# A change to a kernel

A Trainium2 kernel in Tile for eight cores. Each change is traced through the code before it is run; then its result is given, and at the end why.

## The reference

~~~python
import numpy as np
import jax
import jax.numpy as jnp
def _softmax(x, axis=-1):
    return jax.nn.softmax(x, axis=axis)
def _gelu(x):
    return jax.nn.gelu(x, approximate=True)
def _silu(x):
    return jax.nn.silu(x)
def _sigmoid(x):
    return jax.nn.sigmoid(x)
def _layernorm(x, axis=-1, eps=1e-5):
    m = jnp.mean(x, axis=axis, keepdims=True)
    v = jnp.var(x, axis=axis, keepdims=True)
    return (x - m) / jnp.sqrt(v + eps)
def _scatter_add(tgt, idx, src, axis=0):
    return tgt.at[idx].add(src)
def _segment_sum(src, seg, n):
    return jax.ops.segment_sum(src, seg, n)
kernel_name = 'mk_conv_seq_d1_conv_nchw512_abba49'
def setup_float32(seed: int = 0):
    np.random.seed(seed)
    _w = jnp.asarray
    def _rec_inputs():
        import jax
        import jax.numpy as jnp
        _gk = jax.random.key(0)
        x = 7.22e-05 + 1 * jax.random.normal(jax.random.fold_in(_gk, 1), (16, 512, 32, 32), jnp.float32)
        return x
    x = _rec_inputs()
    def _L0_conv_setup():
        import jax, jax.numpy as jnp
        import numpy as np
        import math
        B, C, H, W = (16, 512, 32, 32)
        GROUPS = 32
        EPS = 1e-05
        def group_norm(x, w, b):
            Bx, Cx, Hx, Wx = x.shape
            xg = x.reshape(Bx, GROUPS, Cx // GROUPS, Hx, Wx)
            mean = xg.mean(axis=(2, 3, 4), keepdims=True)
            var = xg.var(axis=(2, 3, 4), keepdims=True)
            xg = (xg - mean) * jax.lax.rsqrt(var + EPS)
            xn = xg.reshape(Bx, Cx, Hx, Wx)
            return xn * w[None, :, None, None] + b[None, :, None, None]
        key = jax.random.key(0)
        ks = jax.random.split(key, 4)
        x = jax.random.normal(ks[0], (B, C, H, W), dtype=jnp.float32)
        gn_w = jnp.ones((C,), dtype=jnp.float32)
        gn_b = jnp.zeros((C,), dtype=jnp.float32)
        qkv_w = jax.random.normal(ks[1], (3 * C, C), dtype=jnp.float32) * (1.0 / math.sqrt(C))
        qkv_b = jnp.zeros((3 * C,), dtype=jnp.float32)
        out_w = jax.random.normal(ks[2], (C, C), dtype=jnp.float32) * (1.0 / math.sqrt(C))
        out_b = jnp.zeros((C,), dtype=jnp.float32)
        return {'x': x, 'gn_w': gn_w, 'gn_b': gn_b, 'qkv_w': qkv_w, 'qkv_b': qkv_b, 'out_w': out_w, 'out_b': out_b}
    _L0_conv_all = _L0_conv_setup()
    _L0_conv_in = {k: v for k, v in _L0_conv_all.items() if k in ('gn_w', 'gn_b', 'qkv_w', 'qkv_b', 'out_w', 'out_b', )}
    del _L0_conv_all
    return {
        "x": x,
        "L0_conv_gn_w": _L0_conv_in["gn_w"],
        "L0_conv_gn_b": _L0_conv_in["gn_b"],
        "L0_conv_qkv_w": _L0_conv_in["qkv_w"],
        "L0_conv_qkv_b": _L0_conv_in["qkv_b"],
        "L0_conv_out_w": _L0_conv_in["out_w"],
        "L0_conv_out_b": _L0_conv_in["out_b"],
    }
def reference_float32(x, L0_conv_gn_w, L0_conv_gn_b, L0_conv_qkv_w, L0_conv_qkv_b, L0_conv_out_w, L0_conv_out_b):
    import jax
    import jax.numpy as jnp
    def _L0_conv_ref(x, gn_w, gn_b, qkv_w, qkv_b, out_w, out_b):
        import jax, jax.numpy as jnp
        import numpy as np
        import math
        B, C, H, W = (16, 512, 32, 32)
        GROUPS = 32
        EPS = 1e-05
        def group_norm(x, w, b):
            Bx, Cx, Hx, Wx = x.shape
            xg = x.reshape(Bx, GROUPS, Cx // GROUPS, Hx, Wx)
            mean = xg.mean(axis=(2, 3, 4), keepdims=True)
            var = xg.var(axis=(2, 3, 4), keepdims=True)
            xg = (xg - mean) * jax.lax.rsqrt(var + EPS)
            xn = xg.reshape(Bx, Cx, Hx, Wx)
            return xn * w[None, :, None, None] + b[None, :, None, None]
        Bx, Cx, Hx, Wx = x.shape
        N = Hx * Wx
        h = group_norm(x, gn_w, gn_b)
        hf = h.reshape(Bx, Cx, N)
        qkv = jnp.einsum('oc,bcn->bon', qkv_w, hf) + qkv_b[None, :, None]
        q, k, v = jnp.split(qkv, 3, axis=1)
        q = q.transpose(0, 2, 1)
        v = v.transpose(0, 2, 1)
        scale = 1.0 / math.sqrt(Cx)
        attn = jnp.einsum('bnc,bcm->bnm', q, k) * scale
        attn = jax.nn.softmax(attn, axis=-1)
        o = jnp.einsum('bnm,bmc->bnc', attn, v)
        o = o.transpose(0, 2, 1)
        o = jnp.einsum('oc,bcn->bon', out_w, o) + out_b[None, :, None]
        return x + o.reshape(Bx, Cx, Hx, Wx)
    def _gn(v, G=32, eps=1e-5):
        B_, C_, H_, W_ = v.shape
        g = v.reshape(B_, G, C_ // G, H_, W_)
        m = jnp.mean(g, axis=(2, 3, 4), keepdims=True)
        s = jnp.var(g, axis=(2, 3, 4), keepdims=True)
        return ((g - m) / jnp.sqrt(s + eps)).reshape(v.shape)
    def _ln_c(v, eps=1e-6):
        m = jnp.mean(v, axis=1, keepdims=True)
        s = jnp.var(v, axis=1, keepdims=True)
        return (v - m) / jnp.sqrt(s + eps)
    def _ln_t(v, eps=1e-5):
        m = jnp.mean(v, axis=-1, keepdims=True)
        s = jnp.var(v, axis=-1, keepdims=True)
        return (v - m) / jnp.sqrt(s + eps)
    def _to_tokens(v):
        B_, C_, H_, W_ = v.shape
        return v.reshape(B_, C_, H_ * W_).transpose(0, 2, 1)
    def _from_tokens(t, like):
        B_, C_, H_, W_ = like.shape
        return t.transpose(0, 2, 1).reshape(B_, C_, H_, W_)
    x = _L0_conv_ref(x, L0_conv_gn_w, L0_conv_gn_b, L0_conv_qkv_w, L0_conv_qkv_b, L0_conv_out_w, L0_conv_out_b)
    return x
_drawn_inputs = setup_float32
def setup_float32(seed=0):
    import zlib
    import numpy as np
    out = dict(_drawn_inputs(seed))
    spreads = {'L0_conv_gn_w': (1.0, 0.6),
     'L0_conv_gn_b': (0.0, 0.1),
     'L0_conv_qkv_b': (0.0, 0.1),
     'L0_conv_out_b': (0.0, 0.1)}
    factors = {}
    for name, (base, spread) in spreads.items():
        noise = np.random.default_rng([zlib.crc32(name.encode()), seed]).standard_normal(out[name].shape)
        drawn = base * np.exp(spread * noise) if base else spread * noise
        out[name] = jnp.asarray(drawn.astype(out[name].dtype))
    for name, factor in factors.items():
        out[name] = (out[name] * factor).astype(out[name].dtype)
    return out
def setup_inputs():
    return {k: jnp.asarray(v).astype(jnp.bfloat16) for k, v in setup_float32(0).items()}
def reference(**inputs):
    out = reference_float32(**{k: v.astype(jnp.float32) for k, v in inputs.items()})
    return jax.tree.map(lambda v: v.astype(jnp.bfloat16), out)
~~~

## The kernel

This version passes the check below.

~~~python
import math
import concourse.bass as bass
import concourse.tile as tile
from concourse import mybir
from concourse.libnrt import get_dma_mask_from_physical, logical_to_physical_core_id
BF = mybir.dt.bfloat16
F32 = mybir.dt.float32
I32 = mybir.dt.int32
ACT = mybir.ActivationFunctionType
ALU = mybir.AluOpType
AX = mybir.AxisListType
ET = mybir.EngineType
P = 128
C = 512
N = 1024
KT = 4
NT = 8
EPS = 1e-5
SCALE = 1.0 / math.sqrt(512.0)
SUM_LO = 1e-18
SUM_HI = 1e18
def input_shard_spec():
    return {"x": (("core_a", "core_b", "hbm"), None, None, None)}
def kernel(tc, ins, outs):
    nc = tc.nc
    x, gn_w, gn_b = ins["x"], ins["L0_conv_gn_w"], ins["L0_conv_gn_b"]
    qkv_w, qkv_b = ins["L0_conv_qkv_w"], ins["L0_conv_qkv_b"]
    out_w, out_b = ins["L0_conv_out_w"], ins["L0_conv_out_b"]
    out = outs[0]
    groups = [list(range(8))]
    out_v = out[:, :, :, :].rearrange("(r t) c h w -> t r c (h w)", t=2)
    mm = nc.tensor.matmul
    rounds = [(0, ct, 0, N) for ct in range(KT)] + [(1, ct, hf * 512, 512) for hf in range(2) for ct in range(KT)]
    with (
        tc.sbuf_pool(name="const", bufs=1) as cp,
        tc.sbuf_pool(name="work", bufs=1) as wp,
        tc.sbuf_pool(name="tmp", bufs=3) as tp,
        tc.sbuf_pool(name="small", bufs=4) as sp,
        tc.psum_pool(name="pS", bufs=4) as ps_s,
        tc.psum_pool(name="pA", bufs=4) as ps_acc,
        tc.tile_pool(name="dram", bufs=1, space=bass.MemoryType.DRAM) as dp,
    ):
        land_d = dp.tile([4, 8, P, N], BF, name="land_d", addr_space="Local")
        land_s = cp.tile([P, 8, 7, 512], BF, name="land_s")
        def land(r, rank):
            return land_d[r, rank] if r < 4 else land_s[:, r - 4, rank - 1, :]
        def acc():
            return ps_acc.tile([P, 512], F32, name="acc")
        def sps():
            return ps_s.tile([P, 512], F32, name="S")
        wq = cp.tile([P, KT, C], BF, name="wq")
        wk = cp.tile([P, KT, C], BF, name="wk")
        wv = cp.tile([P, KT, C], BF, name="wv")
        wo = cp.tile([P, KT, C], BF, name="wo")
        xs = [cp.tile([P, KT, N], BF, name=f"x{b}") for b in range(2)]
        x_d = [x[b].rearrange("(k p) h w -> p k (h w)", p=P) for b in range(2)]
        gw = cp.tile([P, KT], BF, name="gw")
        gb = cp.tile([P, KT], BF, name="gb")
        bq = cp.tile([P, KT], BF, name="bq")
        bv = cp.tile([P, KT], BF, name="bv")
        bo = cp.tile([P, KT], BF, name="bo")
        nc.gpsimd.dma_start(gw[:], gn_w[:].rearrange("(k p) -> p k", p=P))
        nc.gpsimd.dma_start(gb[:], gn_b[:].rearrange("(k p) -> p k", p=P))
        nc.gpsimd.dma_start(bq[:], qkv_b[0:C].rearrange("(k p) -> p k", p=P))
        nc.gpsimd.dma_start(bv[:], qkv_b[2 * C : 3 * C].rearrange("(k p) -> p k", p=P))
        nc.gpsimd.dma_start(bo[:], out_b[:].rearrange("(k p) -> p k", p=P))
        with tc.manual_schedule(engines={ET.SP, ET.Activation}):
            for k in range(KT):
                (nc.sync if k % 2 == 0 else nc.scalar).dma_start(xs[0][:, k, :], x_d[0][:, k, :])
            for k2 in range(2):
                lo, hi = 2 * k2, 2 * k2 + 2
                nc.sync.dma_start(wq[:, lo:hi, :], qkv_w[lo * P : hi * P, :].rearrange("(k p) c -> p k c", p=P))
                nc.scalar.dma_start(wk[:, lo:hi, :], qkv_w[C + lo * P : C + hi * P, :].rearrange("(k p) c -> p k c", p=P))
            nc.sync.dma_start(xs[1][:], x_d[1])
            nc.sync.dma_start(wo[:], out_w[:, :].rearrange("(k p) c -> p k c", p=P))
            nc.sync.dma_start(wv[:], qkv_w[2 * C : 3 * C, :].rearrange("(k p) c -> p k c", p=P))
        ident = cp.tile([P, P], BF, name="ident")
        nc.gpsimd.memset(ident[:], 0.0)
        nc.gpsimd.affine_select(
            out=ident[:], in_=ident[:], compare_op=ALU.not_equal, fill=1.0,
            base=0, pattern=[[-1, P]], channel_multiplier=1,
        )
        ones = cp.tile([P, P], BF, name="ones")
        nc.gpsimd.memset(ones[:], 1.0)
        gavg = cp.tile([P, P], F32, name="gavg")
        nc.gpsimd.memset(gavg[:], 1.0 / 16.0)
        g3 = gavg[:].rearrange("p (g j) -> p g j", j=16)
        nc.gpsimd.affine_select(
            out=g3, in_=g3, compare_op=ALU.is_ge, fill=0.0,
            base=0, pattern=[[-16, 8], [0, 16]], channel_multiplier=1,
        )
        nc.gpsimd.affine_select(
            out=g3, in_=g3, compare_op=ALU.is_ge, fill=0.0,
            base=15, pattern=[[16, 8], [0, 16]], channel_multiplier=-1,
        )
        hs = [cp.tile([P, KT, N], BF, name=f"h{b}") for b in range(2)]
        def gn_stats(b, k):
            st = sp.tile([P, 2, 6], F32, name="bst")
            for i in range(2):
                nc.vector.bn_stats(st[:, i, :], xs[b][:, k, i * 512 : (i + 1) * 512])
            sq = sp.tile([P, 4], F32, name="sq")
            nc.vector.bn_aggr(sq[:, 0:2], st[:].rearrange("p a s -> p (a s)"))
            nc.vector.tensor_tensor(sq[:, 2:3], sq[:, 0:1], sq[:, 0:1], ALU.mult)
            return sq
        def gn_apply(b, k, sq):
            pg = acc()
            mm(pg[:, 0:3], gavg[:], sq[:, 0:3], start=True, stop=True)
            gm = sp.tile([P, 4], F32, name="gm")
            nc.vector.tensor_copy(gm[:, 0:3], pg[:, 0:3])
            var = sp.tile([P, 4], F32, name="var")
            nc.vector.scalar_tensor_tensor(var[:, 0:1], gm[:, 0:1], gm[:, 0:1], gm[:, 2:3], ALU.mult, ALU.subtract)
            nc.vector.scalar_tensor_tensor(var[:, 1:2], gm[:, 1:2], EPS, var[:, 0:1], ALU.add, ALU.subtract)
            nc.scalar.activation(var[:, 2:3], var[:, 1:2], ACT.Ln)
            nc.scalar.activation(var[:, 3:4], var[:, 2:3], ACT.Exp, scale=-0.5)
            ad = sp.tile([P, 2], F32, name="ad")
            nc.vector.tensor_tensor(ad[:, 0:1], var[:, 3:4], gw[:, k : k + 1], ALU.mult)
            nc.vector.scalar_tensor_tensor(ad[:, 1:2], gm[:, 0:1], ad[:, 0:1], gb[:, k : k + 1], ALU.mult, ALU.subtract)
            nc.vector.tensor_scalar(hs[b][:, k, :], xs[b][:, k, :], ad[:, 0:1], ad[:, 1:2], ALU.mult, ALU.subtract)
        msb = cp.tile([P, KT, C], BF, name="msb")
        kb = cp.tile([P, KT], F32, name="kb")
        wot = cp.tile([P, KT, C], BF, name="wot")
        wpt = cp.tile([P, KT, C], BF, name="wpt")
        ob = cp.tile([P, KT], F32, name="ob")
        def prep_m():
            pms = [sps() for _ in range(KT)]
            for k in range(KT):
                for j in range(KT):
                    mm(pms[j][:], wq[:, k, j * P : (j + 1) * P], wk[:, k, :], start=k == 0, stop=k == KT - 1)
            for j in range(KT):
                (nc.scalar.copy if j % 2 else nc.vector.tensor_copy)(msb[:, j, :], pms[j][:])
            pk = acc()
            for j in range(KT):
                for k in range(KT):
                    mm(pk[:, j : j + 1], wk[:, k, j * P : (j + 1) * P], bq[:, k : k + 1], start=k == 0, stop=k == KT - 1)
            nc.vector.tensor_copy(kb[:], pk[:, 0:KT])
        def prep_out():
            for j in range(KT):
                pt = acc()
                for i in range(KT):
                    mm(pt[:, i * P : (i + 1) * P], wo[:, i, j * P : (j + 1) * P], ident[:], start=True, stop=True)
                nc.scalar.copy(wot[:, j, :], pt[:])
            for j in range(KT):
                pm = acc()
                for k in range(KT):
                    mm(pm[:], wv[:, k, j * P : (j + 1) * P], wot[:, k, :], start=k == 0, stop=k == KT - 1)
                nc.scalar.copy(wpt[:, j, :], pm[:])
            pk = acc()
            for j in range(KT):
                for k in range(KT):
                    mm(pk[:, j : j + 1], wot[:, k, j * P : (j + 1) * P], bv[:, k : k + 1], start=k == 0, stop=k == KT - 1)
            nc.vector.tensor_tensor(ob[:], pk[:, 0:KT], bo[:], ALU.add)
        t_t = [wp.tile([P, KT, N], BF, name="t", bufs=2) for b in range(2)]
        v_t = [wp.tile([P, NT, C], BF, name="v") for b in range(2)]
        at_t = [[wp.tile([P, NT, 512], BF, name=f"at{hf}") for hf in range(2)] for b in range(2)]
        rr_t = [[wp.tile([P, 512], F32, name=f"rr{hf}") for hf in range(2)] for b in range(2)]
        def t_proj(b):
            for hf in range(2):
                pts = [acc() for _ in range(KT)]
                order = [(k, j) for k in range(KT) for j in range(KT)] if (b == 0 and hf == 0) else [(k, j) for j in range(KT) for k in range(KT)]
                for k, j in order:
                    mm(pts[j][:], msb[:, k, j * P : (j + 1) * P], hs[b][:, k, hf * 512 : (hf + 1) * 512], start=k == 0, stop=k == KT - 1)
                for j in range(KT):
                    nc.scalar.activation(t_t[b][:, j, hf * 512 : (hf + 1) * 512], pts[j][:], ACT.Identity, bias=kb[:, j : j + 1])
        def v_proj(b):
            for i in range(NT):
                pv = acc()
                for k in range(KT):
                    mm(pv[:], hs[b][:, k, i * P : (i + 1) * P], wpt[:, k, :], start=k == 0, stop=k == KT - 1)
                nc.scalar.copy(v_t[b][:, i, :], pv[:])
        def scores(b, hf):
            at = at_t[b][hf]
            sums = []
            for i in range(NT):
                pS = sps()
                for k in range(KT):
                    mm(pS[:], hs[b][:, k, i * P : (i + 1) * P], t_t[b][:, k, hf * 512 : (hf + 1) * 512], start=k == 0, stop=k == KT - 1)
                nc.scalar.activation(at[:, i, :], pS[:], ACT.Exp, scale=SCALE)
                if i % 2:
                    s = tp.tile([P, 512], BF, name="s1")
                    nc.vector.tensor_tensor(s[:], at[:, i - 1, :], at[:, i, :], ALU.add)
                    sums.append(s)
                if i % 4 == 3:
                    s = tp.tile([P, 512], BF, name="s2")
                    nc.vector.tensor_tensor(s[:], sums[-2][:], sums[-1][:], ALU.add)
                    sums[-2:] = [s]
            s = tp.tile([P, 512], BF, name="s3")
            nc.vector.tensor_tensor(s[:], sums[0][:], sums[1][:], ALU.add)
            return s
        def row_sums(b, hf, s):
            ps = acc()
            mm(ps[:], ones[:], s[:], start=True, stop=True)
            lg = tp.tile([P, 512], F32, name="lg")
            nc.scalar.activation(lg[:], ps[:], ACT.Ln)
            nc.scalar.activation(rr_t[b][hf][:], lg[:], ACT.Exp, scale=-1.0)
        def guard(b, ss):
            nb = 4 * len(ss)
            pf = acc()
            for q, (hf, s) in enumerate(ss):
                for j in range(4):
                    mm(pf[:, q * 4 + j : q * 4 + j + 1], s[:, j * P : (j + 1) * P], ones[:, 0:1], start=True, stop=True)
            c1 = sp.tile([P, 8], F32, name="c1")
            nc.vector.tensor_scalar(c1[:, 0:nb], pf[:, 0:nb], SUM_HI, SUM_LO, ALU.min, ALU.max)
            bad = sp.tile([P, 8], BF, name="bad")
            nc.vector.tensor_tensor(bad[:, 0:nb], c1[:, 0:nb], pf[:, 0:nb], ALU.not_equal)
            return bad, nb
        def guard_count(bad, nb):
            pc = acc()
            mm(pc[0:nb, 0:1], bad[:, 0:nb], ones[:, 0:1], start=True, stop=True)
            cnt = sp.tile([8, 1], BF, name="cnt")
            nc.vector.tensor_copy(cnt[0:nb, :], pc[0:nb, 0:1])
            mm(pc[0:1, 8:9], cnt[0:nb, :], ones[0:nb, 0:1], start=True, stop=True)
            fl = sp.tile([1, 1], I32, name="fl")
            nc.vector.tensor_copy(fl[:], pc[0:1, 8:9])
            return nc.values_load(fl[:], engines=[ET.PE, ET.Activation, ET.DVE], min_val=0, max_val=1 << 20, skip_runtime_bounds_check_because="only compared with zero")
        def safe_softmax(b, hf):
            at = at_t[b][hf]
            nc.vector.memset(rr_t[b][hf][:], 1.0)
            for i in range(4):
                n0 = hf * 512 + i * P
                pS = [sps() for _ in range(2)]
                mx = sp.tile([P, 8], F32, name="mx")
                for mh in range(2):
                    for k in range(KT):
                        mm(pS[mh][:], t_t[b][:, k, n0 : n0 + P], hs[b][:, k, mh * 512 : (mh + 1) * 512], start=k == 0, stop=k == KT - 1)
                    nc.vector.reduce_max(mx[:, mh : mh + 1], pS[mh][:], axis=AX.X)
                nc.vector.tensor_tensor(mx[:, 2:3], mx[:, 0:1], mx[:, 1:2], ALU.max)
                nc.vector.tensor_scalar(mx[:, 3:4], mx[:, 2:3], -SCALE, None, ALU.mult)
                ab = sp.tile([P, N], BF, name="ab", bufs=1)
                for mh in range(2):
                    nc.scalar.activation(ab[:, mh * 512 : (mh + 1) * 512], pS[mh][:], ACT.Exp, bias=mx[:, 3:4], scale=SCALE, accum_out=mx[:, 4 + mh : 5 + mh])
                nc.vector.tensor_tensor(mx[:, 6:7], mx[:, 4:5], mx[:, 5:6], ALU.add)
                nc.vector.reciprocal(mx[:, 7:8], mx[:, 6:7])
                dg = sp.tile([P, P], BF, name="dg", bufs=1)
                nc.vector.tensor_scalar(dg[:], ident[:], mx[:, 7:8], None, ALU.mult)
                for q in range(2):
                    pt = acc()
                    for j in range(4):
                        mb = q * 4 + j
                        mm(pt[:, j * P : (j + 1) * P], ab[:, mb * P : (mb + 1) * P], dg[:], start=True, stop=True)
                    nc.vector.tensor_copy(at[:, q * 4 : (q + 1) * 4, i * P : (i + 1) * P], pt[:].rearrange("p (j n) -> p j n", j=4))
        def n_arrive(r):
            root = logical_to_physical_core_id(0)
            return sum(
                bin(get_dma_mask_from_physical(logical_to_physical_core_id(s), root)).count("1")
                for s in range(1, 8)
            )
        def flush(cc, r):
            b, ct, n0, nl = rounds[r]
            src = land_d[r, 1:8] if r < 4 else land_s[:, r - 4, :, :]
            cc.wait_inc(cc.sems[r], n_arrive(r), acquire=[src])
            dst = out_v[b, 1:8, ct * P : (ct + 1) * P, n0 : n0 + nl]
            if r >= 4:
                dst = dst.rearrange("r c n -> c r n")
            nc.sync.dma_start(dst, src)
        def send(cc, r, o):
            b, ct, n0, nl = rounds[r]
            for arm in tc.SwitchCoreId([ET.Pool, ET.SP], n=128):
                rank = arm.logical % 8
                root = logical_to_physical_core_id(arm.logical - rank)
                if rank == 0:
                    cc.wait_entry_barrier(synchronizes=[land_d[0]])
                    nc.sync.dma_start(out_v[b, 0, ct * P : (ct + 1) * P, n0 : n0 + nl], o[:])
                    if r > 0:
                        flush(cc, r - 1)
                    if r == len(rounds) - 1:
                        flush(cc, r)
                else:
                    cc.remote_dma(
                        land(r, rank), o[:], remote_sem=cc.sems[r],
                        pid=root % 8, routing_id=arm.pa.rid,
                        dma_engine_mask=get_dma_mask_from_physical(arm.pa.phys, root),
                    )
        def av(b, ct, hf, o_ap):
            po = acc()
            for k in range(NT):
                mm(po[:], v_t[b][:, k, ct * P : (ct + 1) * P], at_t[b][hf][:, k, :], start=k == 0, stop=k == NT - 1)
            tm = tp.tile([P, 512], F32, name="tm")
            nc.vector.tensor_tensor(tm[:], po[:], rr_t[b][hf][:], ALU.mult)
            nc.vector.scalar_tensor_tensor(o_ap, tm[:], ob[:, ct : ct + 1], xs[b][:, ct, hf * 512 : (hf + 1) * 512], ALU.add, ALU.add)
        with (
            tc.collective(replica_groups=groups, shared_outs=[land_d[:], land_s[:]], sems=len(rounds)) as cc,
            tc.manual_schedule(engines={ET.PE}),
        ):
            prep_m()
            sq0 = [gn_stats(0, k) for k in range(KT)]
            for k in range(KT):
                gn_apply(0, k, sq0[k])
            t_proj(0)
            s0 = [scores(0, hf) for hf in range(2)]
            sq1 = [gn_stats(1, k) for k in range(KT)]
            prep_out()
            for hf in range(2):
                row_sums(0, hf, s0[hf])
            bad = guard(0, list(enumerate(s0)))
            v_proj(0)
            for k in range(KT):
                gn_apply(1, k, sq1[k])
            rv = guard_count(*bad)
            t_proj(1)
            with tc.If(rv > 0):
                for hf in range(2):
                    safe_softmax(0, hf)
            for ct in range(KT):
                o = cp.tile([P, N], BF, name=f"o0_{ct}")
                for hf in range(2):
                    av(0, ct, hf, o[:, hf * 512 : (hf + 1) * 512])
                send(cc, ct, o)
            s1 = scores(1, 0)
            v_proj(1)
            row_sums(1, 0, s1)
            bad = guard(1, [(0, s1)])
            rv = guard_count(*bad)
            def out1(hf, ct):
                o = cp.tile([P, 512], BF, name=f"o1_{hf}_{ct}")
                av(1, ct, hf, o[:])
                send(cc, 4 + hf * 4 + ct, o)
            with tc.If(rv > 0):
                safe_softmax(1, 0)
            out1(0, 0)
            out1(0, 1)
            s1 = scores(1, 1)
            out1(0, 2)
            row_sums(1, 1, s1)
            bad = guard(1, [(1, s1)])
            rv = guard_count(*bad)
            out1(0, 3)
            with tc.If(rv > 0):
                safe_softmax(1, 1)
            for ct in range(KT):
                out1(1, ct)
~~~

## The check

Each version is built for the chip and then run in the instruction-level simulator with its race detector on. The run must end, and the outputs must be finite and agree with the reference within bounds. A version can fail by a data race, a semaphore race, a deadlock, NaN or inf, wrong values, a read of memory that it has not written, or a refusal by the build. The simulator fills memory that was never written with NaN and refuses most reads of bytes that still belong to an earlier tile. Tile gives a tile its slot at its first write; tiles of one tag take their slots in the order in which the code first writes them, while other ready work may be reordered; a deadlock over slots is found when the kernel is built. The race detector takes semaphore waits and drains, with what follows from them, as order. Queue order serves between TensorE's matmuls and transposes, except in the row-tile case below; on another engine it does not order a compute instruction's write after an earlier compute instruction's read, whatever the distance. It also counts as data races, when nothing orders them, two engines on one PSUM bank and 32-partition quadrant, reads included; two matmuls from different row tiles of one tiling mode into one bank and quadrant; and two Pool instructions in which different Q7 cores both read or both write the same 16 partitions, the cores being counted from each operand's start partition. A wait on an engine's compute instruction covers its earlier compute instructions. Most reads of SBUF or PSUM bytes last written under another tensor's name are refused, padding included.

## Change 1, to the kernel above

~~~diff
--- before.py
+++ after.py
@@ -19,8 +19,10 @@
 SCALE = 1.0 / math.sqrt(512.0)
 SUM_LO = 1e-18
 SUM_HI = 1e18
+SEGS = [[(0, 512), (512, 512)], [(0, 512), (512, 256), (768, 256)]]
 def input_shard_spec():
-    return {"x": (("core_a", "core_b", "hbm"), None, None, None)}
+    axes = ("core_a", "core_b", "hbm")
+    return {"x": (axes, None, None, None), "L0_conv_out_w": (axes, None)}
 def kernel(tc, ins, outs):
     nc = tc.nc
     x, gn_w, gn_b = ins["x"], ins["L0_conv_gn_w"], ins["L0_conv_gn_b"]
@@ -30,7 +32,9 @@
     groups = [list(range(8))]
     out_v = out[:, :, :, :].rearrange("(r t) c h w -> t r c (h w)", t=2)
     mm = nc.tensor.matmul
-    rounds = [(0, ct, 0, N) for ct in range(KT)] + [(1, ct, hf * 512, 512) for hf in range(2) for ct in range(KT)]
+    rounds = [(0, ct, 0, N) for ct in range(KT)]
+    rounds += [(1, ct, n0, nl) for n0, nl in SEGS[1] for ct in range(KT)]
+    NR = len(rounds)
     with (
         tc.sbuf_pool(name="const", bufs=1) as cp,
         tc.sbuf_pool(name="work", bufs=1) as wp,
@@ -41,9 +45,11 @@
         tc.tile_pool(name="dram", bufs=1, space=bass.MemoryType.DRAM) as dp,
     ):
         land_d = dp.tile([4, 8, P, N], BF, name="land_d", addr_space="Local")
-        land_s = cp.tile([P, 8, 7, 512], BF, name="land_s")
+        land_s = cp.tile([P, KT, 7, N], BF, name="land_s")
+        wall = cp.tile([P, 8, 258], BF, name="wall")
         def land(r, rank):
-            return land_d[r, rank] if r < 4 else land_s[:, r - 4, rank - 1, :]
+            b, ct, n0, nl = rounds[r]
+            return land_d[ct, rank] if b == 0 else land_s[:, ct, rank - 1, n0 : n0 + nl]
         def acc():
             return ps_acc.tile([P, 512], F32, name="acc")
         def sps():
@@ -51,29 +57,27 @@
         wq = cp.tile([P, KT, C], BF, name="wq")
         wk = cp.tile([P, KT, C], BF, name="wk")
         wv = cp.tile([P, KT, C], BF, name="wv")
-        wo = cp.tile([P, KT, C], BF, name="wo")
+        wor = cp.tile([64, C], BF, name="wor")
         xs = [cp.tile([P, KT, N], BF, name=f"x{b}") for b in range(2)]
         x_d = [x[b].rearrange("(k p) h w -> p k (h w)", p=P) for b in range(2)]
-        gw = cp.tile([P, KT], BF, name="gw")
-        gb = cp.tile([P, KT], BF, name="gb")
-        bq = cp.tile([P, KT], BF, name="bq")
-        bv = cp.tile([P, KT], BF, name="bv")
-        bo = cp.tile([P, KT], BF, name="bo")
-        nc.gpsimd.dma_start(gw[:], gn_w[:].rearrange("(k p) -> p k", p=P))
-        nc.gpsimd.dma_start(gb[:], gn_b[:].rearrange("(k p) -> p k", p=P))
-        nc.gpsimd.dma_start(bq[:], qkv_b[0:C].rearrange("(k p) -> p k", p=P))
-        nc.gpsimd.dma_start(bv[:], qkv_b[2 * C : 3 * C].rearrange("(k p) -> p k", p=P))
-        nc.gpsimd.dma_start(bo[:], out_b[:].rearrange("(k p) -> p k", p=P))
+        vecs = cp.tile([20, P], BF, name="vecs")
         with tc.manual_schedule(engines={ET.SP, ET.Activation}):
             for k in range(KT):
                 (nc.sync if k % 2 == 0 else nc.scalar).dma_start(xs[0][:, k, :], x_d[0][:, k, :])
+            for i, d in enumerate((gn_w[:], gn_b[:], qkv_b[0:C], qkv_b[2 * C : 3 * C], out_b[:])):
+                nc.gpsimd.dma_start(vecs[4 * i : 4 * i + 4, :], d.rearrange("(k p) -> k p", p=P))
             for k2 in range(2):
                 lo, hi = 2 * k2, 2 * k2 + 2
                 nc.sync.dma_start(wq[:, lo:hi, :], qkv_w[lo * P : hi * P, :].rearrange("(k p) c -> p k c", p=P))
                 nc.scalar.dma_start(wk[:, lo:hi, :], qkv_w[C + lo * P : C + hi * P, :].rearrange("(k p) c -> p k c", p=P))
-            nc.sync.dma_start(xs[1][:], x_d[1])
-            nc.sync.dma_start(wo[:], out_w[:, :].rearrange("(k p) c -> p k c", p=P))
+            for k2 in range(2):
+                nc.sync.dma_start(xs[1][:, 2 * k2 : 2 * k2 + 2, :], x_d[1][:, 2 * k2 : 2 * k2 + 2, :])
+            nc.sync.dma_start(wor[:], out_w[:, :])
             nc.sync.dma_start(wv[:], qkv_w[2 * C : 3 * C, :].rearrange("(k p) c -> p k c", p=P))
+        warm = cp.tile([P, 512], BF, name="warm")
+        nc.vector.memset(warm[:], 0.0)
+        epst = cp.tile([P, 1], F32, name="epst")
+        nc.vector.memset(epst[:], EPS)
         ident = cp.tile([P, P], BF, name="ident")
         nc.gpsimd.memset(ident[:], 0.0)
         nc.gpsimd.affine_select(
@@ -94,134 +98,155 @@
             base=15, pattern=[[16, 8], [0, 16]], channel_multiplier=-1,
         )
         hs = [cp.tile([P, KT, N], BF, name=f"h{b}") for b in range(2)]
-        def gn_stats(b, k):
-            st = sp.tile([P, 2, 6], F32, name="bst")
-            for i in range(2):
-                nc.vector.bn_stats(st[:, i, :], xs[b][:, k, i * 512 : (i + 1) * 512])
-            sq = sp.tile([P, 4], F32, name="sq")
-            nc.vector.bn_aggr(sq[:, 0:2], st[:].rearrange("p a s -> p (a s)"))
-            nc.vector.tensor_tensor(sq[:, 2:3], sq[:, 0:1], sq[:, 0:1], ALU.mult)
-            return sq
-        def gn_apply(b, k, sq):
-            pg = acc()
-            mm(pg[:, 0:3], gavg[:], sq[:, 0:3], start=True, stop=True)
-            gm = sp.tile([P, 4], F32, name="gm")
-            nc.vector.tensor_copy(gm[:, 0:3], pg[:, 0:3])
-            var = sp.tile([P, 4], F32, name="var")
-            nc.vector.scalar_tensor_tensor(var[:, 0:1], gm[:, 0:1], gm[:, 0:1], gm[:, 2:3], ALU.mult, ALU.subtract)
-            nc.vector.scalar_tensor_tensor(var[:, 1:2], gm[:, 1:2], EPS, var[:, 0:1], ALU.add, ALU.subtract)
-            nc.scalar.activation(var[:, 2:3], var[:, 1:2], ACT.Ln)
-            nc.scalar.activation(var[:, 3:4], var[:, 2:3], ACT.Exp, scale=-0.5)
-            ad = sp.tile([P, 2], F32, name="ad")
-            nc.vector.tensor_tensor(ad[:, 0:1], var[:, 3:4], gw[:, k : k + 1], ALU.mult)
-            nc.vector.scalar_tensor_tensor(ad[:, 1:2], gm[:, 0:1], ad[:, 0:1], gb[:, k : k + 1], ALU.mult, ALU.subtract)
-            nc.vector.tensor_scalar(hs[b][:, k, :], xs[b][:, k, :], ad[:, 0:1], ad[:, 1:2], ALU.mult, ALU.subtract)
         msb = cp.tile([P, KT, C], BF, name="msb")
         kb = cp.tile([P, KT], F32, name="kb")
-        wot = cp.tile([P, KT, C], BF, name="wot")
-        wpt = cp.tile([P, KT, C], BF, name="wpt")
+        vt = cp.tile([P, 20], F32, name="vt")
+        bqv = cp.tile([P, 8], BF, name="bqv")
+        wot = cp.tile([P, KT, 2, 64], BF, name="wot")
+        wps = cp.tile([P, 258], BF, name="wps")
         ob = cp.tile([P, KT], F32, name="ob")
+        def warm_pe(n):
+            pw = acc()
+            for _ in range(n):
+                mm(pw[:], warm[:, 0:P], warm[:], start=True, stop=True)
+        def load_vecs():
+            pv = acc()
+            mm(pv[:, 0:20], vecs[:], ident[0:20, 0:20], start=True, stop=True)
+            nc.vector.tensor_copy(vt[:], pv[:, 0:20])
+            nc.vector.tensor_copy(bqv[:], pv[:, 8:16])
+        def gn_stats(b):
+            sq = sp.tile([P, KT, 3], F32, name="sq")
+            for k in range(KT):
+                st = sp.tile([P, 2, 6], F32, name="bst")
+                for i in range(2):
+                    nc.vector.bn_stats(st[:, i, :], xs[b][:, k, i * 512 : (i + 1) * 512])
+                nc.vector.bn_aggr(sq[:, k, 0:2], st[:].rearrange("p a s -> p (a s)"))
+            nc.vector.tensor_tensor(sq[:, :, 2], sq[:, :, 0], sq[:, :, 0], ALU.mult)
+            return sq
+        def gn_apply(b, sq):
+            pg = acc()
+            mm(pg[:, 0:12], gavg[:], sq[:].rearrange("p k s -> p (k s)"), start=True, stop=True)
+            gm = sp.tile([P, KT, 3], F32, name="gm")
+            nc.vector.tensor_copy(gm[:].rearrange("p k s -> p (k s)"), pg[:, 0:12])
+            v = sp.tile([P, 6, KT], F32, name="var")
+            nc.vector.tensor_tensor(v[:, 0, :], gm[:, :, 0], gm[:, :, 0], ALU.mult)
+            nc.vector.tensor_tensor(v[:, 1, :], gm[:, :, 1], gm[:, :, 2], ALU.add)
+            nc.vector.tensor_tensor(v[:, 2, :], v[:, 1, :], v[:, 0, :], ALU.subtract)
+            nc.scalar.activation(v[:, 3, :], v[:, 2, :], ACT.Sqrt, bias=epst[:])
+            nc.vector.reciprocal(v[:, 4, :], v[:, 3, :])
+            ad = sp.tile([P, 2, KT], F32, name="ad")
+            nc.vector.tensor_tensor(ad[:, 0, :], v[:, 4, :], vt[:, 0:4], ALU.mult)
+            nc.vector.tensor_tensor(v[:, 5, :], gm[:, :, 0], ad[:, 0, :], ALU.mult)
+            nc.vector.tensor_tensor(ad[:, 1, :], v[:, 5, :], vt[:, 4:8], ALU.subtract)
+            for k in range(KT):
+                nc.vector.tensor_scalar(hs[b][:, k, :], xs[b][:, k, :], ad[:, 0, k : k + 1], ad[:, 1, k : k + 1], ALU.mult, ALU.subtract)
         def prep_m():
             pms = [sps() for _ in range(KT)]
             for k in range(KT):
                 for j in range(KT):
                     mm(pms[j][:], wq[:, k, j * P : (j + 1) * P], wk[:, k, :], start=k == 0, stop=k == KT - 1)
             for j in range(KT):
-                (nc.scalar.copy if j % 2 else nc.vector.tensor_copy)(msb[:, j, :], pms[j][:])
+                nc.scalar.copy(msb[:, j, :], pms[j][:])
             pk = acc()
             for j in range(KT):
                 for k in range(KT):
-                    mm(pk[:, j : j + 1], wk[:, k, j * P : (j + 1) * P], bq[:, k : k + 1], start=k == 0, stop=k == KT - 1)
+                    mm(pk[:, j : j + 1], wk[:, k, j * P : (j + 1) * P], bqv[:, k : k + 1], start=k == 0, stop=k == KT - 1)
             nc.vector.tensor_copy(kb[:], pk[:, 0:KT])
-        def prep_out():
-            for j in range(KT):
-                pt = acc()
-                for i in range(KT):
-                    mm(pt[:, i * P : (i + 1) * P], wo[:, i, j * P : (j + 1) * P], ident[:], start=True, stop=True)
-                nc.scalar.copy(wot[:, j, :], pt[:])
-            for j in range(KT):
-                pm = acc()
-                for k in range(KT):
-                    mm(pm[:], wv[:, k, j * P : (j + 1) * P], wot[:, k, :], start=k == 0, stop=k == KT - 1)
-                nc.scalar.copy(wpt[:, j, :], pm[:])
-            pk = acc()
+        def prep_out_slice():
+            pt = acc()
+            for i in range(KT):
+                mm(pt[:, i * 64 : (i + 1) * 64], wor[:, i * P : (i + 1) * P], ident[0:64, 0:64], start=True, stop=True)
+            for q in range(2):
+                nc.scalar.copy(wot[:, :, q, :], pt[:, 0:256].rearrange("p (i c) -> p i c", i=KT))
+            pm = acc()
             for j in range(KT):
                 for k in range(KT):
-                    mm(pk[:, j : j + 1], wot[:, k, j * P : (j + 1) * P], bv[:, k : k + 1], start=k == 0, stop=k == KT - 1)
-            nc.vector.tensor_tensor(ob[:], pk[:, 0:KT], bo[:], ALU.add)
+                    mm(pm[:, j * 64 : (j + 1) * 64], wv[:, k, j * P : (j + 1) * P], wot[:, k, 0, :], start=k == 0, stop=k == KT - 1)
+            for k in range(KT):
+                mm(pm[:, 256:257], wot[:, k, :, :].rearrange("p q c -> p (q c)"), bqv[:, 4 + k : 5 + k], start=k == 0, stop=k == KT - 1)
+            nc.scalar.copy(wps[:, 0:257], pm[:, 0:257])
+            nc.vector.tensor_tensor(wps[:, 257:258], pm[:, 256:257], wps[:, 256:257], ALU.subtract)
+        def gather_out(cc):
+            cc.remote_dma_broadcast_einops(wall[:], wps[:], remote_sem=cc.sems[NR], repeat="R p f -> S p R f")
+            cc.wait_inc(cc.sems[NR], 16, acquire=[wall[:]])
+        def out_bias():
+            for q in range(2):
+                part = slice(q * 64, q * 64 + 64)
+                hi, lo = (wall[part, :, c].rearrange("p (k q) -> p k q", q=2)[:, :, q] for c in (256, 257))
+                nc.vector.tensor_tensor(ob[part, :], lo, vt[part, 16:20], ALU.add)
+                nc.vector.tensor_tensor(ob[part, :], ob[part, :], hi, ALU.add)
         t_t = [wp.tile([P, KT, N], BF, name="t", bufs=2) for b in range(2)]
         v_t = [wp.tile([P, NT, C], BF, name="v") for b in range(2)]
         at_t = [[wp.tile([P, NT, 512], BF, name=f"at{hf}") for hf in range(2)] for b in range(2)]
         rr_t = [[wp.tile([P, 512], F32, name=f"rr{hf}") for hf in range(2)] for b in range(2)]
-        def t_proj(b):
-            for hf in range(2):
+        def at_ap(b, n0, nl, i):
+            hf, o = divmod(n0, 512)
+            return at_t[b][hf][:, i, o : o + nl]
+        def rr_ap(b, n0, nl):
+            hf, o = divmod(n0, 512)
+            return rr_t[b][hf][:, o : o + nl]
+        def t_proj(b, hf):
+            if b == 0:
+                pts = [acc() for _ in range(KT)] if hf == 0 else [sps() for _ in range(KT)]
+                order = [(k, j) for k in range(KT) for j in range(KT)] if hf == 0 else [(k, j) for j in range(KT) for k in range(KT)]
+            else:
                 pts = [acc() for _ in range(KT)]
-                order = [(k, j) for k in range(KT) for j in range(KT)] if (b == 0 and hf == 0) else [(k, j) for j in range(KT) for k in range(KT)]
-                for k, j in order:
-                    mm(pts[j][:], msb[:, k, j * P : (j + 1) * P], hs[b][:, k, hf * 512 : (hf + 1) * 512], start=k == 0, stop=k == KT - 1)
-                for j in range(KT):
-                    nc.scalar.activation(t_t[b][:, j, hf * 512 : (hf + 1) * 512], pts[j][:], ACT.Identity, bias=kb[:, j : j + 1])
-        def v_proj(b):
-            for i in range(NT):
-                pv = acc()
-                for k in range(KT):
-                    mm(pv[:], hs[b][:, k, i * P : (i + 1) * P], wpt[:, k, :], start=k == 0, stop=k == KT - 1)
-                nc.scalar.copy(v_t[b][:, i, :], pv[:])
-        def scores(b, hf):
-            at = at_t[b][hf]
+                order = [(k, j) for j in range(KT) for k in range(KT)]
+            for k, j in order:
+                mm(pts[j][:], msb[:, k, j * P : (j + 1) * P], hs[b][:, k, hf * 512 : (hf + 1) * 512], start=k == 0, stop=k == KT - 1)
+            for j in range(KT):
+                nc.scalar.activation(t_t[b][:, j, hf * 512 : (hf + 1) * 512], pts[j][:], ACT.Identity, bias=kb[:, j : j + 1])
+        def v_proj(b, i):
+            pv = acc()
+            for k in range(KT):
+                mm(pv[:], hs[b][:, k, i * P : (i + 1) * P], wall[:, :, k * 64 : (k + 1) * 64], start=k == 0, stop=k == KT - 1)
+            nc.scalar.copy(v_t[b][:, i, :], pv[:])
+        def scores(b, n0, nl, hook=None):
             sums = []
             for i in range(NT):
                 pS = sps()
                 for k in range(KT):
-                    mm(pS[:], hs[b][:, k, i * P : (i + 1) * P], t_t[b][:, k, hf * 512 : (hf + 1) * 512], start=k == 0, stop=k == KT - 1)
-                nc.scalar.activation(at[:, i, :], pS[:], ACT.Exp, scale=SCALE)
+                    mm(pS[:, 0:nl], hs[b][:, k, i * P : (i + 1) * P], t_t[b][:, k, n0 : n0 + nl], start=k == 0, stop=k == KT - 1)
+                nc.scalar.activation(at_ap(b, n0, nl, i), pS[:, 0:nl], ACT.Exp, scale=SCALE)
                 if i % 2:
                     s = tp.tile([P, 512], BF, name="s1")
-                    nc.vector.tensor_tensor(s[:], at[:, i - 1, :], at[:, i, :], ALU.add)
+                    nc.vector.tensor_tensor(s[:, 0:nl], at_ap(b, n0, nl, i - 1), at_ap(b, n0, nl, i), ALU.add)
                     sums.append(s)
                 if i % 4 == 3:
                     s = tp.tile([P, 512], BF, name="s2")
-                    nc.vector.tensor_tensor(s[:], sums[-2][:], sums[-1][:], ALU.add)
+                    nc.vector.tensor_tensor(s[:, 0:nl], sums[-2][:, 0:nl], sums[-1][:, 0:nl], ALU.add)
                     sums[-2:] = [s]
+                if hook is not None:
+                    hook(i)
             s = tp.tile([P, 512], BF, name="s3")
-            nc.vector.tensor_tensor(s[:], sums[0][:], sums[1][:], ALU.add)
+            nc.vector.tensor_tensor(s[:, 0:nl], sums[0][:, 0:nl], sums[1][:, 0:nl], ALU.add)
             return s
-        def row_sums(b, hf, s):
+        def row_sums(b, n0, nl, s, prev=None):
             ps = acc()
-            mm(ps[:], ones[:], s[:], start=True, stop=True)
-            lg = tp.tile([P, 512], F32, name="lg")
-            nc.scalar.activation(lg[:], ps[:], ACT.Ln)
-            nc.scalar.activation(rr_t[b][hf][:], lg[:], ACT.Exp, scale=-1.0)
-        def guard(b, ss):
-            nb = 4 * len(ss)
-            pf = acc()
-            for q, (hf, s) in enumerate(ss):
-                for j in range(4):
-                    mm(pf[:, q * 4 + j : q * 4 + j + 1], s[:, j * P : (j + 1) * P], ones[:, 0:1], start=True, stop=True)
-            c1 = sp.tile([P, 8], F32, name="c1")
-            nc.vector.tensor_scalar(c1[:, 0:nb], pf[:, 0:nb], SUM_HI, SUM_LO, ALU.min, ALU.max)
-            bad = sp.tile([P, 8], BF, name="bad")
-            nc.vector.tensor_tensor(bad[:, 0:nb], c1[:, 0:nb], pf[:, 0:nb], ALU.not_equal)
-            return bad, nb
-        def guard_count(bad, nb):
-            pc = acc()
-            mm(pc[0:nb, 0:1], bad[:, 0:nb], ones[:, 0:1], start=True, stop=True)
-            cnt = sp.tile([8, 1], BF, name="cnt")
-            nc.vector.tensor_copy(cnt[0:nb, :], pc[0:nb, 0:1])
-            mm(pc[0:1, 8:9], cnt[0:nb, :], ones[0:nb, 0:1], start=True, stop=True)
-            fl = sp.tile([1, 1], I32, name="fl")
-            nc.vector.tensor_copy(fl[:], pc[0:1, 8:9])
-            return nc.values_load(fl[:], engines=[ET.PE, ET.Activation, ET.DVE], min_val=0, max_val=1 << 20, skip_runtime_bounds_check_because="only compared with zero")
-        def safe_softmax(b, hf):
-            at = at_t[b][hf]
-            nc.vector.memset(rr_t[b][hf][:], 1.0)
-            for i in range(4):
-                n0 = hf * 512 + i * P
+            mm(ps[:, 0:nl], ones[:], s[:, 0:nl], start=True, stop=True)
+            lim = sp.tile([1, 4], F32, name="lim")
+            nc.vector.tensor_reduce(lim[:, 0:1], ps[0:1, 0:nl], axis=AX.X, op=ALU.max)
+            nc.vector.tensor_reduce(lim[:, 1:2], ps[0:1, 0:nl], axis=AX.X, op=ALU.min)
+            if prev is None:
+                nc.vector.tensor_scalar(lim[:, 2:3], lim[:, 0:1], SUM_HI, None, ALU.is_gt)
+            else:
+                nc.vector.scalar_tensor_tensor(lim[:, 2:3], lim[:, 0:1], SUM_HI, prev[:], ALU.is_gt, ALU.add)
+            fl = sp.tile([1, 1], F32, name="fl")
+            nc.vector.scalar_tensor_tensor(fl[:], lim[:, 1:2], SUM_LO, lim[:, 2:3], ALU.is_lt, ALU.add)
+            fi = sp.tile([1, 1], I32, name="fi")
+            nc.vector.tensor_copy(fi[:], fl[:])
+            nc.vector.reciprocal(rr_ap(b, n0, nl), ps[:, 0:nl])
+            return fl, fi
+        def safe_softmax(b, n0, nl):
+            nc.vector.memset(rr_ap(b, n0, nl), 1.0)
+            for m0 in range(n0, n0 + nl, P):
+                hf, o = divmod(m0, 512)
+                at = at_t[b][hf]
                 pS = [sps() for _ in range(2)]
                 mx = sp.tile([P, 8], F32, name="mx")
                 for mh in range(2):
                     for k in range(KT):
-                        mm(pS[mh][:], t_t[b][:, k, n0 : n0 + P], hs[b][:, k, mh * 512 : (mh + 1) * 512], start=k == 0, stop=k == KT - 1)
+                        mm(pS[mh][:], t_t[b][:, k, m0 : m0 + P], hs[b][:, k, mh * 512 : (mh + 1) * 512], start=k == 0, stop=k == KT - 1)
                     nc.vector.reduce_max(mx[:, mh : mh + 1], pS[mh][:], axis=AX.X)
                 nc.vector.tensor_tensor(mx[:, 2:3], mx[:, 0:1], mx[:, 1:2], ALU.max)
                 nc.vector.tensor_scalar(mx[:, 3:4], mx[:, 2:3], -SCALE, None, ALU.mult)
@@ -237,7 +262,15 @@
                     for j in range(4):
                         mb = q * 4 + j
                         mm(pt[:, j * P : (j + 1) * P], ab[:, mb * P : (mb + 1) * P], dg[:], start=True, stop=True)
-                    nc.vector.tensor_copy(at[:, q * 4 : (q + 1) * 4, i * P : (i + 1) * P], pt[:].rearrange("p (j n) -> p j n", j=4))
+                    nc.vector.tensor_copy(at[:, q * 4 : (q + 1) * 4, o : o + P], pt[:].rearrange("p (j n) -> p j n", j=4))
+        def guarded(b, segs, fi):
+            rv = nc.values_load(
+                fi[:], engines=[ET.PE, ET.Activation, ET.DVE], min_val=0, max_val=1 << 20,
+                skip_runtime_bounds_check_because="only compared with zero",
+            )
+            with tc.If(rv > 0):
+                for n0, nl in segs:
+                    safe_softmax(b, n0, nl)
         def n_arrive(r):
             root = logical_to_physical_core_id(0)
             return sum(
@@ -246,13 +279,16 @@
             )
         def flush(cc, r):
             b, ct, n0, nl = rounds[r]
-            src = land_d[r, 1:8] if r < 4 else land_s[:, r - 4, :, :]
+            src = land_d[ct, 1:8] if b == 0 else land_s[:, ct, :, n0 : n0 + nl]
             cc.wait_inc(cc.sems[r], n_arrive(r), acquire=[src])
             dst = out_v[b, 1:8, ct * P : (ct + 1) * P, n0 : n0 + nl]
-            if r >= 4:
+            if b == 1:
                 dst = dst.rearrange("r c n -> c r n")
             nc.sync.dma_start(dst, src)
-        def send(cc, r, o):
+        sent = []
+        def send(cc, o):
+            r = len(sent)
+            sent.append(r)
             b, ct, n0, nl = rounds[r]
             for arm in tc.SwitchCoreId([ET.Pool, ET.SP], n=128):
                 rank = arm.logical % 8
@@ -262,7 +298,7 @@
                     nc.sync.dma_start(out_v[b, 0, ct * P : (ct + 1) * P, n0 : n0 + nl], o[:])
                     if r > 0:
                         flush(cc, r - 1)
-                    if r == len(rounds) - 1:
+                    if r == NR - 1:
                         flush(cc, r)
                 else:
                     cc.remote_dma(
@@ -270,61 +306,73 @@
                         pid=root % 8, routing_id=arm.pa.rid,
                         dma_engine_mask=get_dma_mask_from_physical(arm.pa.phys, root),
                     )
-        def av(b, ct, hf, o_ap):
+        def av(b, ct, n0, nl, o_ap):
             po = acc()
             for k in range(NT):
-                mm(po[:], v_t[b][:, k, ct * P : (ct + 1) * P], at_t[b][hf][:, k, :], start=k == 0, stop=k == NT - 1)
+                mm(po[:, 0:nl], v_t[b][:, k, ct * P : (ct + 1) * P], at_ap(b, n0, nl, k), start=k == 0, stop=k == NT - 1)
             tm = tp.tile([P, 512], F32, name="tm")
-            nc.vector.tensor_tensor(tm[:], po[:], rr_t[b][hf][:], ALU.mult)
-            nc.vector.scalar_tensor_tensor(o_ap, tm[:], ob[:, ct : ct + 1], xs[b][:, ct, hf * 512 : (hf + 1) * 512], ALU.add, ALU.add)
+            nc.vector.tensor_tensor(tm[:, 0:nl], po[:, 0:nl], rr_ap(b, n0, nl), ALU.mult)
+            nc.vector.scalar_tensor_tensor(o_ap, tm[:, 0:nl], ob[:, ct : ct + 1], xs[b][:, ct, n0 : n0 + nl], ALU.add, ALU.add)
         with (
-            tc.collective(replica_groups=groups, shared_outs=[land_d[:], land_s[:]], sems=len(rounds)) as cc,
-            tc.manual_schedule(engines={ET.PE}),
+            tc.collective(replica_groups=groups, shared_outs=[land_d[:], land_s[:], wall[:]], sems=NR + 1) as cc,
+            tc.manual_schedule(engines={ET.PE, ET.Activation, ET.DVE}),
         ):
+            dummy = sp.tile([P, 2], F32, name="dummy")
+            nc.scalar.activation(dummy[:, 0:1], epst[:], ACT.Sqrt)
+            warm_pe(10)
+            load_vecs()
             prep_m()
-            sq0 = [gn_stats(0, k) for k in range(KT)]
-            for k in range(KT):
-                gn_apply(0, k, sq0[k])
-            t_proj(0)
-            s0 = [scores(0, hf) for hf in range(2)]
-            sq1 = [gn_stats(1, k) for k in range(KT)]
-            prep_out()
+            sq0 = gn_stats(0)
+            gn_apply(0, sq0)
+            t_proj(0, 0)
+            prep_out_slice()
+            gather_out(cc)
+            t_proj(0, 1)
+            sq1 = gn_stats(1)
+            gn_apply(1, sq1)
+            nc.scalar.activation(dummy[:, 1:2], epst[:], ACT.Exp)
+            (a0, a1), (b0, b1, b2) = SEGS
+            state = {}
+            s_a0 = scores(0, *a0)
+            def hook_a(i):
+                if i == 2:
+                    state["a0"] = row_sums(0, *a0, s_a0)
+            s_a1 = scores(0, *a1, hook=hook_a)
+            out_bias()
+            for i in range(NT):
+                v_proj(0, i)
+                if i == 1:
+                    _, fi0 = row_sums(0, *a1, s_a1, prev=state["a0"][0])
             for hf in range(2):
-                row_sums(0, hf, s0[hf])
-            bad = guard(0, list(enumerate(s0)))
-            v_proj(0)
-            for k in range(KT):
-                gn_apply(1, k, sq1[k])
-            rv = guard_count(*bad)
-            t_proj(1)
-            with tc.If(rv > 0):
-                for hf in range(2):
-                    safe_softmax(0, hf)
+                t_proj(1, hf)
+            guarded(0, SEGS[0], fi0)
             for ct in range(KT):
                 o = cp.tile([P, N], BF, name=f"o0_{ct}")
-                for hf in range(2):
-                    av(0, ct, hf, o[:, hf * 512 : (hf + 1) * 512])
-                send(cc, ct, o)
-            s1 = scores(1, 0)
-            v_proj(1)
-            row_sums(1, 0, s1)
-            bad = guard(1, [(0, s1)])
-            rv = guard_count(*bad)
-            def out1(hf, ct):
-                o = cp.tile([P, 512], BF, name=f"o1_{hf}_{ct}")
-                av(1, ct, hf, o[:])
-                send(cc, 4 + hf * 4 + ct, o)
-            with tc.If(rv > 0):
-                safe_softmax(1, 0)
-            out1(0, 0)
-            out1(0, 1)
-            s1 = scores(1, 1)
-            out1(0, 2)
-            row_sums(1, 1, s1)
-            bad = guard(1, [(1, s1)])
-            rv = guard_count(*bad)
-            out1(0, 3)
-            with tc.If(rv > 0):
-                safe_softmax(1, 1)
+                for n0, nl in SEGS[0]:
+                    av(0, ct, n0, nl, o[:, n0 : n0 + nl])
+                send(cc, o)
+            def out1(seg, ct):
+                n0, nl = seg
+                o = cp.tile([P, nl], BF, name=f"o1_{n0}_{ct}")
+                av(1, ct, n0, nl, o[:])
+                send(cc, o)
+            s_b0 = scores(1, *b0)
+            for i in range(NT):
+                v_proj(1, i)
+                if i == 1:
+                    _, fi1 = row_sums(1, *b0, s_b0)
+            guarded(1, [b0], fi1)
+            out1(b0, 0)
+            out1(b0, 1)
+            s_b1 = scores(1, *b1)
+            out1(b0, 2)
+            _, fi2 = row_sums(1, *b1, s_b1)
+            s_b2 = scores(1, *b2)
+            out1(b0, 3)
+            _, fi3 = row_sums(1, *b2, s_b2)
+            guarded(1, [b1], fi2)
             for ct in range(KT):
-                out1(1, ct)
+                out1(b1, ct)
+            guarded(1, [b2], fi3)
+            for ct in range(KT):
+                out1(b2, ct)
~~~

### Trace

1. Hunks in order.
- `SEGS` is added and the shard spec splits `out_w` into 64 rows per core.
- `rounds` grows from 12 to 16 entries, with `NR` = 16.
- `land_s` becomes `[P, 4, 7, 1024]` and `wall` `[P, 8, 258]` is new. `wor` `[64, C]` replaces `wo`.
- One `vecs` `[20, P]` replaces five vector tiles. `warm` and `epst` are new.
- Group norm is batched over k and uses `Sqrt` and `reciprocal`.
- `prep_out` becomes a 64-column slice plus a broadcast on `cc.sems[NR]`. `out_bias` builds `ob` from `wall`.
- Score, sum and output functions take `(n0, nl)`. The guard becomes a max/min test in `row_sums`.
- `send` counts with `sent`. Activation and DVE join the manual schedule, and the main sequence is reordered.

2. Landing indices. For `b == 0`, `land_d[ct, rank]` equals the old `land_d[r, rank]`. For r=4 the round is (1,0,0,512), for r=8 (1,0,512,256), and for r=15 (1,3,768,256). Calls to `send` run o0 ct 0..3, `b0` 0..3, `b1` 0..3, `b2` 0..3, so `len(sent)` is 0..15 in exactly that order. Column ranges 0–511, 512–767 and 768–1023 are disjoint per `ct`, so an arrival for one round does not touch a flush of another. Each round has its own semaphore. The final send flushes 14, then 15.

3. Vectors. `vecs` rows 4i..4i+3 hold gw, gb, bq, bv, bo. The matmul with `ident[0:20, 0:20]` gives `pv[p, c] = vecs[c, p]`. Thus `vt[:, 0:4]` is gw, 4:8 gb and 16:20 bo, while `bqv` takes 8:16, that is bq and then bv. All 20 rows are written before use and both operands start at partition 0. DVE reads one PSUM input per copy.

4. Group norm. `sq[:, k, :]` holds mean, var, mean². The fp32 matmul has 12 columns. `v2 = E[var] + E[mean²] - E[mean]²`, which is the old expression before EPS, and `bias=epst[:]` adds EPS inside the square root. `ad1 = mean*a - gb`, so `x*a - ad1` is correct. Every slice of `v` is written before its read: slice 5 is written by the multiply just before the subtract.

5. Output weight slice. `pt[:, i*64..]` = transpose of `wor[:, i*P..]`, giving v channels by 64 outputs. `pm[:, j*64..]` sums over k the product of `wv` and `wot[:, k, 0, :]`. Do the later starts in the same bank spoil earlier groups? The Trainium skill's PSUM page says a first matmul clears bits and not data, and the groups run one after another on different columns. Nothing accumulates into an earlier group afterwards. Column 256 has lhsT `(q c)` of 128 columns, so partition q*64+c gets the bias product for output c on both halves.

6. `wps`. The ACT copy writes 0:257, then DVE writes 257 from `pm[:, 256:257]` minus the rounded value. It reads column 256, so a wait on ACT exists and the two engines do not meet in the bank. All 258 columns are written before the broadcast.

7. Use of `wall`. `wall[:, R, k*64:(k+1)*64]` over R=0..7 is outputs R*64+c, 512 columns in channel order, matching `out_w` rows per rank. The moving operand is `[P, 8, 64]` against `pv[:]` `[P, 512]`: counts agree at 512, while whether the builder insists on equal shapes is not shown. For `ob[part, k]`, channel k*128+q*64+c is rank 2k+q, and `rearrange("p (k q)")[:, :, q]` selects it. Both halves start at partitions 0 and 64 on all operands, so the quadrants agree.

8. Semaphore of the gather. Eight senders reach each core, itself included by the R/S expression, and the wait is 16. This is consistent with two increments per sender, but the expansion of `remote_dma_broadcast_einops` is not printed. `sems=NR + 1` = 17 gives index 16 an owner used only here, and it is waited once. `wall` is in `shared_outs` and the wait acquires it, so readers on PE and DVE follow. Every core issues its send before anything that needs another core's data, since `wps` depends only on local loads.

9. Slots under the now fixed ACT and DVE orders. Accumulators have four slots. `t_proj(0, 0)` takes four after `pw`, `pv`, `pk`, `pg`. `pw` has no reader, and the others are read by DVE operations earlier in its order. `prep_out_slice` takes two once the ACT identities, already ahead in ACT order, finish. `t_proj(0, 1)` takes the four S slots freed by the `msb` copies. Could fixed order close a cycle? `hook_a` at i=2 needs only `s_a0`, complete before `s_a1` starts. `v_proj(0)` needs `wall`, independent of later local work.

10. Work tiles with one buffer. `at_t[1][0]` is first written in `scores(1, *b0)`, after every `av(0, ...)` on PE. `v_t[1]` and `rr_t[1][0]` come later still. `at_t[1][1]` is written by `b1` and then `b2` in separate columns. The s1 tag has three slots. The fourth s1 comes at i=7, after the s2 at i=3 has read the first two. The fifth `fi`, that of `b2`, takes the slot of the a0 `fi`, which has no reader, and `fi2` stays live until its load.

11. `row_sums`. Every partition of `ps` carries the same sum, so row 0 suffices for the limits. Only DVE reads `ps`. The prior flag joins through `prev`, giving the a0 and a1 union. `lim` column 2 is written in both branches before `fl`. A sum of zero would make the reciprocal infinite, but exponentials of scaled scores summed over 1024 keys stay far inside 1e-18..1e18 for these normalised inputs.

12. `safe_softmax` over `b1` visits m0=512 and 640, writing o=0 and 128; over `b2` 768 and 896, writing 256 and 384. `b2` sums computed before the `b1` guard occupy other `rr` columns. In `av`, `at_ap(1, 768, 256, k)` resolves to hf=1, o=256, correctly.

13. Space. `land_s` stays 57344 bytes. `wall` adds 4128, `warm` 1024 and `wps` about 544, while `wo`, `wot` and `wpt` shrink by 4096 + 3072 + 4096 less 1024 for `wor`, and `lg` leaves. The total falls.

14. Forecast: no fault follows from the printed lines. The riskiest new access is the remote write into `wall`, closed by `cc.wait_inc(cc.sems[NR], 16, acquire=[wall[:]])`. The residual doubts are that count, the entry of the peers before the broadcast, and the 3-D moving operand. A pass is expected.

Verdict before the run: it passes the check (chance of passing: 77 in 100).

### Result

The version passed the check.

## Why change 1 passed

A near version produced NaN or inf:

~~~text
concourse.bass_interp.WorkerFailure: Worker process crashed during simulation: 1 (exit code 1)
Worker 1 raised bass_rust.NonfiniteError: wps_166 has 4 nan elements, 0.012112403100775194%
~~~

From that version to this one:

~~~diff
--- before.py
+++ after.py
@@ -165,6 +165,6 @@
             for k in range(KT):
                 mm(pm[:, 256:257], wot[:, k, :, :].rearrange("p q c -> p (q c)"), bqv[:, 4 + k : 5 + k], start=k == 0, stop=k == KT - 1)
-            nc.scalar.copy(wps[:, 0:256], pm[:, 0:256])
-            nc.scalar.copy(wps[:, 256:258].bitcast(F32), pm[:, 256:257])
+            nc.scalar.copy(wps[:, 0:257], pm[:, 0:257])
+            nc.vector.tensor_tensor(wps[:, 257:258], pm[:, 256:257], wps[:, 256:257], ALU.subtract)
         def gather_out(cc):
             cc.remote_dma_broadcast_einops(wall[:], wps[:], remote_sem=cc.sems[NR], repeat="R p f -> S p R f")
@@ -173,6 +173,7 @@
             for q in range(2):
                 part = slice(q * 64, q * 64 + 64)
-                src = wall[part, :, 256:258].bitcast(F32).rearrange("p (k q) o -> p k (q o)", q=2)[:, :, q]
-                nc.vector.tensor_tensor(ob[part, :], src, vt[part, 16:20], ALU.add)
+                hi, lo = (wall[part, :, c].rearrange("p (k q) -> p k q", q=2)[:, :, q] for c in (256, 257))
+                nc.vector.tensor_tensor(ob[part, :], lo, vt[part, 16:20], ALU.add)
+                nc.vector.tensor_tensor(ob[part, :], ob[part, :], hi, ALU.add)
         t_t = [wp.tile([P, KT, N], BF, name="t", bufs=2) for b in range(2)]
         v_t = [wp.tile([P, NT, C], BF, name="v") for b in range(2)]
~~~

The easiest place to break was the bias column sent through the bf16 tile `wps`. The near version stored an fp32 value there with `wps[:, 256:258].bitcast(F32)`, and the broadcast source `wps[:]` presents the same four bytes as two bf16 elements. The lower sixteen bits of an fp32 number are arbitrary mantissa bits. Where they have a bf16 exponent of all ones and a nonzero fraction, they read as NaN although the fp32 value is finite.

The message fits: `wps_166 has 4 nan elements`, and 4 of 128 × 258 = 33024 elements is 0.0121 %. The two halves `q` carry the same 64 sums, so an even count is natural: likely two sums, each held twice. Which instruction raised it is not printed; likely the broadcast that reads `wps[:]` as bf16.

Here `nc.scalar.copy(wps[:, 0:257], pm[:, 0:257])` stores a rounded high part. The `ALU.subtract` line stores the remainder, also as a genuine bf16 number. `out_bias` adds `lo`, the output bias and `hi` into the fp32 `ob`, so most of the precision stays. The rule here, that every element of the sent `wps[:]` must be finite under the dtype by which it is read, comes from the message and the code.

The arrival is covered too: a `repeat=` push adds 2 per sender, 16 from eight, which the declared wait on `wall[:]` holds readers for.

On a chip. No chip run of this version is shown, and a pass in the simulator leaves that open.

The trace in hindsight. The forecast was right. Steps 6 to 8 carry it: all 258 columns of `wps` are written, the copy precedes the subtraction that reads column 256, the rank and half indices agree, and 16 arrivals are declared. Step 6 never asks why the value is split in two, or whether every sent element is finite as bf16, so the risk that the near run shows stays unexamined. Step 8 inferred two increments per sender without the printed expansion; the settled count of 16 confirms it. Step 11 rested on an estimate of the inputs' scores; the finite run agrees. The pass also settles step 7's doubt about the `[P, 8, 64]` moving operand and step 14's about peer entry before the broadcast.

To carry over. When a change packs fp32 values into a bf16 tile that is then sent under its bf16 name, check that each half is a finite bf16 number; a rounded part plus a remainder is, raw fp32 bits need not be.
